# A change to a kernel

A Trainium2 kernel in raw Bass. Each change is traced through the code before it is run; then its result is given, and at the end why.

## The inputs

From the reference program:

~~~python
kernel_name = 'mk_pixart_seq_d2_seqx_r8_73e909'
~~~

The reference program's inputs, by name, type and shape:

~~~text
x: float32 [2, 512, 128]
ctx_1024: float32 [2, 77, 128]
cond_1024: float32 [2, 128]
L0_xcond_ln1_g: float32 [128]
L0_xcond_ln1_b: float32 [128]
L0_xcond_aff1_w: float32 [128, 256]
L0_xcond_aff1_b: float32 [256]
L0_xcond_ln2_g: float32 [128]
L0_xcond_ln2_b: float32 [128]
L0_xcond_aff2_w: float32 [128, 256]
L0_xcond_aff2_b: float32 [256]
L0_xcond_sa_qw: float32 [128, 128]
L0_xcond_sa_qb: float32 [128]
L0_xcond_sa_kw: float32 [128, 128]
L0_xcond_sa_kb: float32 [128]
L0_xcond_sa_vw: float32 [128, 128]
L0_xcond_sa_vb: float32 [128]
L0_xcond_sa_ow: float32 [128, 128]
L0_xcond_sa_ob: float32 [128]
L0_xcond_ca_qw: float32 [128, 128]
L0_xcond_ca_qb: float32 [128]
L0_xcond_ca_kw: float32 [128, 128]
L0_xcond_ca_kb: float32 [128]
L0_xcond_ca_vw: float32 [128, 128]
L0_xcond_ca_vb: float32 [128]
L0_xcond_ca_ow: float32 [128, 128]
L0_xcond_ca_ob: float32 [128]
L0_xcond_ffn_w1: float32 [128, 512]
L0_xcond_ffn_b1: float32 [512]
L0_xcond_ffn_w2: float32 [512, 128]
L0_xcond_ffn_b2: float32 [128]
L1_xcond_ln_gamma: float32 [128]
L1_xcond_ln_beta: float32 [128]
L1_xcond_Wq: float32 [128, 128]
L1_xcond_Wk: float32 [128, 128]
L1_xcond_Wv: float32 [128, 128]
L1_xcond_router_W: float32 [384, 3]
L1_xcond_router_b: float32 [3]
L1_xcond_e_w1: float32 [3, 384, 256]
L1_xcond_e_b1: float32 [3, 256]
L1_xcond_e_w2: float32 [3, 256, 128]
L1_xcond_e_b2: float32 [3, 128]
L1_xcond_gate_w1: float32 [384, 128]
L1_xcond_gate_b1: float32 [128]
L1_xcond_gate_w2: float32 [128, 128]
L1_xcond_gate_b2: float32 [128]
L1_xcond_out_w: float32 [128, 128]
L1_xcond_out_b: float32 [128]
~~~

## The kernel

This version passes the check below. Parts that the changes do not touch are left out, as marked.

~~~python
from contextlib import ExitStack
import concourse.bass as bass
from concourse import mybir
F32 = mybir.dt.float32
BF16 = mybir.dt.bfloat16
ALU = mybir.AluOpType
ACT = mybir.ActivationFunctionType
AX = mybir.AxisListType
B, L, D = 2, 512, 128
H, DH = 16, 8
LC = 77
DFF = 512
P = 128
QT = L // P
E, RH = 3, 256
RC = RH // P
NE = E * RC + 1
NF = DFF // P
EPS = 1e-5
SCALE = 1.0 / (DH ** 0.5)
SCALE1 = D ** -0.5
HEADS = 4
GROUPS = H // HEADS
PARTS = 3
Q_RUNS = [(0, 0, 3), (3, 1, 2), (5, 2, 1)]
K_RUNS = [(5, None, 1), (3, None, 2), (0, None, 3)]
STACK_DMAS = 16 * 3
STRIP_DMAS = 16 * 2
STACK = 6 * DH
STRIP = 64
VECTORS = [("ln1_g", 1), ("ln1_b", 1), ("aff1_b", 2), ("ln2_g", 1), ("ln2_b", 1), ("aff2_b", 2),
# ... lines 32 to 35 left out
EARLY = [("vec", sum(n for _, n in VECTORS)), ("aff1_w", 2 * D), ("sa_qw", D), ("sa_kw", D),
         ("sa_vw", D)]
LATE = [("ctxT", B * LC), ("ca_kw", D), ("ca_vw", D), ("Wk", D), ("WqT", D), ("Wv", D),
# ... lines 39 to 41 left out
def places(fields):
    at, out = 0, {}
    for name, n in fields:
        out[name] = at
        at += n
    return out, at
VEC_AT, _ = places(VECTORS)
EARLY_AT, EARLY_N = places(EARLY)
LATE_AT, LATE_N = places(LATE)
SELF, CROSS = 0, 1
TWO_ONES = 1 + 0x3F80 / 2 ** 23
EVENTS = (4 * QT, 4)
OPENING = 2
LEAD = 8
BLOCKS = [(kind, k) for k in range(H // 4) for kind in ("q", "k")]
BUILT = H // 4
FIRST = 4
K_SLOTS = (0, 1, 2, 0, 1, 0)
Q_SLOTS = (0, 0, 0, 1, 1, 2)
ROUND = (0, 1, "M", "M", 2, "V", 3, "M", "M")
WITH_V = ROUND.index("V")
RING = GROUPS
HIDDEN_RING = (3, 6)
CHUNKS = (NE - 1,) + tuple(range(NE - 1))
def plan():
    steps = []
    units = [(kind, b, g) for kind in (SELF, CROSS) for b in range(B) for g in range(GROUPS)]
    rounds = [(u, kt) for u in units for kt in range(QT if u[0] == SELF else 1)]
    todo = [(u, e) for u in units for e in range(EVENTS[u[0]])]
    due = {}
    reach = 2 * GROUPS
    def maxima(last_unit):
        if todo and units.index(todo[0][0]) < last_unit:
            u, e = todo.pop(0)
            steps.append(("maxima", u, e))
            if e == EVENTS[u[0]] - 1:
                steps.append(("split",) + u)
    def put(n, place, step):
        due.setdefault((n, place), []).append(step)
    fill = [("turn_in",), ("block", 4), ("block", 5), ("block", 6), ("block", 7), ("early_v", 0)]
    later = [("early_q",), ("early_k",), ("early_v", 1)]
    steps.append(("stack0",))
    maxima(1)
    for n in range(EVENTS[SELF] - 1):
        maxima(1)
        if n % 2 and fill:
            steps.append(fill.pop(0))
    maxima(2)
    maxima(2)
    steps.append(later.pop(0))
    steps.append(("mrows",) + units[0])
    for n in range(LEAD - 2):
        maxima(2)
        if n % 2 == 0 and later:
            steps.append(later.pop(0))
    steps.append(("stack1",))
    put(0, len(ROUND) - 1, ("ctx_k",))
    put(1, len(ROUND) - 1, ("ctx_v",))
    put(1, len(ROUND) - 1, ("stack_x",))
    put(3, 0, ("strips_q1",))
    put(7, 0, ("strips_k1",))
    for n, step in ((3, "small_ln"), (4, "small_hidden"), (7, "small_router")):
        put(n, len(ROUND) - 1, (step,))
    put(11, 0, ("strips_x",))
    for n in range(3):
        put(11 + n, len(ROUND) - 1, ("fold", n))
    for n, (unit, kt) in enumerate(rounds):
        kind, b, g = unit
        at = units.index(unit)
        last = kt == (QT if kind == SELF else 1) - 1
        if unit == (CROSS, 1, 0):
            steps.append(("values",) + rounds[n - 1] + (n - 1,))
            chain = [step for where in sorted(due) for step in due[where] if step[0] != "reach"]
            due.clear()
            gather, natural, normalise, turn, project, residual = chain
            def group_maxima():
                for _ in range(EVENTS[CROSS]):
                    maxima(len(units))
            steps.extend([gather, ("xblock", 0), ("xblock", 1), natural, normalise, ("xblock", 2)])
            group_maxima()
            steps.extend([turn, ("xblock", 3)])
            group_maxima()
            steps.extend([project, residual, ("xblock", 4), ("mrows", CROSS, 1, 0), ("xblock", 5), ("norm", 0, 0)])
            group_maxima()
            steps.extend([("mrows", CROSS, 1, 1), ("xblock", 6), ("xblock", 7), ("norm_back", 0, 0)])
            group_maxima()
            for c in range(NF):
                steps.append(("ffn1", 0, c))
                if c < 2:
                    steps.append(("mrows", CROSS, 1, GROUPS - 2 + c))
            for c in range(NF):
                put(n + c // 2, WITH_V - 1 + 2 * (c % 2), ("ffn2", 0, c))
            put(n + 2, 0, ("norm", 1, 0))
            put(n + 3, len(ROUND) - 1, ("norm_back", 1, 0))
        if kind == SELF and kt == 2 and units[at + 1][0] == SELF:
            put(n, WITH_V + 2, ("mrows",) + units[at + 1])
        if unit == (SELF, 1, GROUPS - 1):
            put(n, WITH_V + 2, ("mrows", CROSS, 0, kt))
        if last and g % 2 == 1:
            r = g // 2
            put(n + 1, WITH_V + 1, ("gather", kind, b, r))
            put(n + 2, 0 if kind == SELF else WITH_V + 1, ("natural", kind, b, r))
            put(n + 2, 1 if kind == SELF else WITH_V + 2, ("normalise", kind, b, r))
            if r == 1:
                put(n + 2, WITH_V + 2, ("turn", kind, b))
                put(n + 3, WITH_V - 1, ("project", kind, b))
                put(n + 3, WITH_V, ("residual", kind, b))
                if kind == SELF:
                    put(n + 3, len(ROUND) - 1, ("queries", b))
                    put(n + 4, 1, ("rests", b))
                    put(n + 5, len(ROUND) - 1, ("reach", (3 + b) * GROUPS))
                    if b == 0:
                        put(n + 7, len(ROUND) - 1, ("strips_q",))
        for place, token in enumerate(ROUND):
            for step in due.pop((n, place), []):
                if step[0] == "reach":
                    reach = step[1]
                else:
                    steps.append(step)
            if token == "M":
                maxima(reach)
            elif token == "V" and n and unit != (CROSS, 1, 0):
                steps.append(("values",) + rounds[n - 1] + (n - 1,))
            elif token == "V":
                pass
            else:
                steps.append(("scores", unit, kt, n, token))
                steps.append(("exps", unit, kt, n, token))
    steps += [("values",) + rounds[-1] + (len(rounds) - 1,), ("gather", CROSS, 1, 1)]
    steps += [("context", 0), ("natural", CROSS, 1, 1), ("hidden_x", 0, 0), ("normalise", CROSS, 1, 1)]
    steps += [("turn", CROSS, 1), ("hidden_x", 0, 1), ("context_probs", 0), ("project", CROSS, 1), ("residual", CROSS, 1)]
    steps += [("context_value", 0), ("norm", 0, 1)]
    steps += [("hidden_ev", 0, 0), ("router", 0), ("hidden_ev", 0, 1)]
    steps += hidden(0, 2, 3)
    steps += [("norm_back", 0, 1), ("router_probs", 0)]
    steps += hidden(0, 3, 4) + [("gate", 0)]
    steps += [("ffn1", 1, c) for c in range(NF)]
    steps += hidden(0, 4, 5) + [("expert", 0, 0)]
    steps += [("ffn2", 1, c) for c in range(NF)]
    steps += hidden(0, 5, 6) + [("tanh", 0), ("norm", 1, 1)] + hidden(0, 6, 7)
    steps += [("expert", 0, 1), ("norm_back", 1, 1), ("expert", 0, 2), ("context", 1), ("out", 0)]
    steps += [("hidden_x", 1, c) for c in range(3)] + [("context_probs", 1)]
    steps += [("hidden_x", 1, 3), ("context_value", 1), ("hidden_x", 1, 4), ("hidden_x", 1, 5)]
    steps += [("hidden_ev", 1, 0), ("router", 1), ("hidden_ev", 1, 1), ("hidden_ev", 1, 2), ("router_probs", 1)]
    steps += [("gate", 1), ("hidden_ev", 1, 3), ("expert", 1, 0), ("hidden_ev", 1, 4), ("tanh", 1), ("hidden_x", 1, 6)]
    steps += [("hidden_ev", 1, 5), ("expert", 1, 1), ("hidden_ev", 1, 6), ("expert", 1, 2), ("out", 1)]
    return steps
def hidden(b, first, end):
    return [(half, b, c) for c in range(first, end) for half in ("hidden_x", "hidden_ev")]
def counts(steps):
    seen, out = {}, []
    for s in steps:
        k = s[0]
        out.append(seen.get(k, 0))
        seen[k] = out[-1] + 1
    return out
def block_program(nc, x_nat, x_T, early, late, router_b, rows, out):
    steps = plan()
    nth = counts(steps)
    TURNS = {"mrows": "mT_out", "natural": "o_out", "turn": "oT_out", "project": "x_out",
             "queries": "rest_qx", "ctx_k": "kxf_out", "ctx_v": "v1_out", "small_ln": "ln_copied",
             "small_hidden": "hidden_copied", "small_router": "router_copied", "fold": "fold_out"}
    bank_reader, before = [], ("v_out", 2)
    for st, n in zip(steps, nth):
        bank_reader.append(before)
        if st == ("queries", 0):
            before = ("qxf_out", 1)
        elif st[0] in TURNS:
            before = (TURNS[st[0]], 1 if st[0] == "queries" else n + 1)
    event_at, ev = {}, 0
    for s in steps:
        if s[0] == "maxima":
            event_at[s[1:]] = ev
            ev += 1
# ... lines 216 to 220 left out
    ROUNDS = sum(s[0] == "scores" for s in steps) // HEADS
# ... lines 222 to 225 left out
    with ExitStack() as ctx:
        def sb(name, shape, dt=F32):
            return ctx.enter_context(nc.sbuf_tensor(name, shape, dt))
        def psum(name, shape, dt=F32):
            return ctx.enter_context(nc.psum_tensor(name, shape, dt))
        def sem(name):
            return ctx.enter_context(nc.semaphore(name))
# ... lines 233 to 251 left out
        QS = sb("QS", [P, B, H // 2, L], BF16)
        KS = sb("KS", [P, B, H // 2, L], BF16)
        QX = sb("QX", [P, B, H // 2, L], BF16)
        KX = sb("KX", [P, H // 2, B * LC], BF16)
# ... lines 256 to 265 left out
        VS = sb("VS", [P, B * QT, H, 32])
        VX = sb("VX", [LC, B, H, 32])
        PT = sb("PT", [P, 2, HEADS, L])
# ... lines 269 to 272 left out
        U = sb("U", [P, 2, L])
        rden = sb("rden", [P, 2, QT, 8])
        O = sb("O", [P, QT, D])
        OT = sb("OT", [P, L])
# ... lines 277 to 297 left out
        S = psum("S", [P, 3, 512])
        ST = psum("ST", [P, 3, 512])
        UP = psum("UP", [P, 512])
        MB = psum("MB", [P, 512])
        MB16 = MB[:, :].bitcast(BF16)
        def bank(b, i):
            n = 4 * b + i
            if n < 4:
                return ST[:, n, :] if n < 3 else S[:, 2, :]
            return [S[:, 0, :], S[:, 1, :], UP[:, :], MB[:, :]][n - 4]
        def block_bank(n):
            if n < FIRST:
                return [ST[:, 2, :], S[:, 2, :], ST[:, 0, :], MB[:, :]][n]
            return [ST[:, 1, :], ST[:, 2, :], ST[:, 0, :]][(n - FIRST) % 3]
        def mlp_bank(b, c):
            return S[:, c % 2, :] if b == 0 else bank(b, c)
        def mlp_out_bank(b):
            return S[:, 0, :] if b == 0 else bank(b, 3)
        def eh(b, c):
            return ehf[b][:, c * L:(c + 1) * L]
        def norm_bank(site, b, i):
            return S[:, i, :] if (site, b) == (1, 0) else bank(b, i)
        def hidden_bank(b, c):
            if b == 0:
                return bank(0, c % HIDDEN_RING[0])
            return [bank(1, 0), bank(1, 1), bank(0, 2), bank(0, 3), bank(0, 0), bank(0, 1)][c % HIDDEN_RING[1]]
        def expert_bank(b, e):
            return [bank(0, 3), bank(0, 1), bank(0, 2)][e] if b == 0 else [bank(1, 3), bank(1, 1), bank(0, 2)][e]
        def gate_bank(b):
            return bank(0, 3) if b == 0 else bank(1, 2)
        scr_q = nc.dram_tensor("scr_q", [B + 1, 6, P, L], BF16, kind="Internal").ap()
        scr_k = nc.dram_tensor("scr_k", [B, 6, P, L], BF16, kind="Internal").ap()
        scr_kx = nc.dram_tensor("scr_kx", [6, P, B * LC], BF16, kind="Internal").ap()
        def ve(name, i=0, n=1):
            at = EARLY_AT["vec"] + VEC_AT[name] + i
            return w_early[:, at:at + n]
        def we(name, i=0, n=D):
            at = EARLY_AT[name] + i * D
            return w_early[:, at:at + n]
        def wl(name, i=0, n=D):
            at = LATE_AT[name] + i * D
            return w_late[:, at:at + n]
        names = """ld_x0 ld_x1 ld_early ld_xT ld_late ld_small ident16_set ident_set consts ones_set vs_set late_set zeros_set
            selq_zero selk_zero selq_set selk_set kones_set
            aff_ready aff_out stats_out rstd_in rstd_out bn_out normed_out normT_ready xnT_out0 xnT_out1
            q_ready k_ready v_ready q1_out k1_out v_out q2_out k2_out rest_q rest_k q3_out k3_out
            block_ready block_act block_dve qf_ready qf_out split1
            stack_q0 stack_k0 strips_0 stack_q1 stack_k1 stack_qx0 stack_kx strips_1 strips_qx0 xblock_ready xblock_act
            ctx_ready ctx_v_ready kxf_out split_x strips_kx vx_out kT1_out v1_out
            ln_ready hidden_ready router_ready ln_copied hidden_copied router_copied
            mod_step mod2_step mod2_out small_out
            s_ready max_out mp1 mp2 mparts mrows_ready mT_out mrows_in0 mrows_in1
            st_ready exp_out u_ready u_out nat_ready rden_out o_out turn_ready oT_out
            proj_ready x_out qx_ready qx1_out qxf_out split_qx rest_qx qx2_out qx3_out
            n_ready n_stats n_aggr n_var n_rstd n_normed nT_ready nT_out0 nT_out1
            f_ready f_out f2_ready x3_out l_s_ready l_max l_sub l_exp l_sum l_rec l_p l_pT l_pT_out
            l_ev l_ev_out r_ready r_lg r_mx r_sub r_exp r_sum r_rec r_p
# ... lines 355 to 358 left out
        block = ctx.enter_context(nc.Block())
        def stack(eng, scr, dense, runs, done, parts):
            for at, first, times in runs:
                name, n = parts[times - 1 if first is None else first]
                eng.wait_ge(s[name], n)
                if first is None:
                    src = dense[:, 0:times, :]
                else:
                    src = dense[:, first:first + 1, :].to_broadcast([P, times, dense.shape[2]])
                eng.dma_start(scr[at:at + times].rearrange("i p t -> p i t"), src).then_inc(done, 16)
        def strips(eng, dst, scr, done, k0=0):
            for q in range(2):
                src = scr[:, 64 * q:64 * q + 64, :].rearrange("i (d k) t -> i d k t", d=DH)
                eng.dma_start(dst[STRIP * q:STRIP * q + STACK, k0:, :].rearrange("p k t -> p (k t)"),
                              src[:, :, k0:, :].rearrange("i d k t -> i d (k t)")).then_inc(done, 16)
        @block.sync
        def _(sp):
            sp.dma_start(xn[:, 0:QT, :], x_nat[:, 0:QT, :]).then_inc(s["ld_x0"], 16)
            sp.dma_start(w_early[:, :], early).then_inc(s["ld_early"], 16)
            sp.dma_start(xn[:, QT:B * QT, :], x_nat[:, QT:B * QT, :]).then_inc(s["ld_x1"], 16)
            sp.dma_start(w_late[:, :], late).then_inc(s["ld_late"], 16)
            sp.dma_start(xT[:, :, :], x_T).then_inc(s["ld_xT"], 16)
            sp.dma_start(rb_row[:, :], router_b).then_inc(s["ld_small"], 16)
            sp.dma_start(wide_rows[:, :, :], rows).then_inc(s["ld_small"], 16)
            for i, step in enumerate(steps):
                if step[0] == "mrows":
                    kind, b, g = step[1:]
                    n = nth[i]
                    sp.wait_ge(s["mT_out"], n + 1)
                    dst = QS if kind == SELF else QX
                    for q in range(2):
                        row = STRIP * q + STACK
                        sp.dma_start(dst[row:row + PARTS, b, 2 * g:2 * g + 2, :],
                                     mT[2 * PARTS * q:2 * PARTS * (q + 1), n % 2, :]
                                     ).then_inc(s[f"mrows_in{n % 2}"], 16)
                elif step[0] == "stack1":
                    stack(sp, scr_q[1], part1[:, 0, :, :], Q_RUNS, s["stack_q1"], [("split1", x) for x in (1, 3, 4)])
                    stack(sp, scr_k[1], part1[:, 1, :, :], K_RUNS, s["stack_k1"], [("split1", x) for x in (5, 7, 8)])
                elif step[0] == "strips_q1":
                    sp.wait_ge(s["stack_q1"], STACK_DMAS)
                    strips(sp, QS[:, 1, :, :], scr_q[1], s["strips_1"])
                elif step[0] == "strips_k1":
                    sp.wait_ge(s["late_set"], 1)
                    sp.wait_ge(s["stack_k1"], STACK_DMAS)
                    strips(sp, KS[:, 1, :, :], scr_k[1], s["strips_1"])
                elif step[0] == "stack_x":
                    stack(sp, scr_kx, partx[:, :, :], K_RUNS, s["stack_kx"], [("split_x", x) for x in (1, 3, 4)])
                elif step[0] == "strips_x":
                    sp.wait_ge(s["ones_set"], 2)
                    sp.wait_ge(s["stack_kx"], STACK_DMAS)
                    strips(sp, KX[:, :, :], scr_kx, s["strips_kx"])
            for b in range(B):
                for half in range(2):
                    sp.wait_ge(s["y_out"], 2 * b + half + 1)
                    sp.dma_start(out[b, half * L // 2:(half + 1) * L // 2, :].rearrange("(t p) d -> p t d", p=P),
                                 y[:, b, half * L // 2:(half + 1) * L // 2].rearrange("p (t d) -> p t d", d=D)
                                 ).then_inc(s["stored"], 16)
            sp.wait_ge(s["stored"], 2 * 16 * B)
        @block.gpsimd
        def _(pool):
            g = nc.gpsimd
            def select_ones(t, n, sem, pattern):
                pool.wait_ge(s["zeros_set"], n)
                g.affine_select(out=t, in_=t, compare_op=ALU.not_equal, fill=1.0, base=0, pattern=pattern,
                                channel_multiplier=1).then_inc(sem, 1)
# ... lines 424 to 429 left out
            def ones_columns(t, sem):
                v = t.rearrange("p a (r s j) c -> p (a r) s j c", s=2, j=HEADS)
                for sl in range(2):
                    g.memset(v[:, :, sl, :, 16 * sl + DH], 1.0).then_inc(sem, 1)
# ... lines 434 to 439 left out
            def parts_of(full, dense, sem, n):
                g.tensor_copy(dense[:, 0, :], full).then_inc(sem, 1)
                pool.wait_ge(sem, n + 1)
                g.tensor_tensor(full, full, dense[:, 0, :], ALU.subtract).then_inc(sem, 1)
                pool.wait_ge(sem, n + 2)
                g.tensor_copy(dense[:, 1, :], full).then_inc(sem, 1)
                pool.wait_ge(sem, n + 3)
                g.tensor_tensor(dense[:, 2, :], full, dense[:, 1, :], ALU.subtract).then_inc(sem, 1)
            for i, step in enumerate(steps):
                if step[0] == "split":
                    n = nth[i]
                    sl = n % RING
                    k, b, grp = step[1:]
                    pool.wait_ge(s["max_out"], event_at[(k, b, grp), EVENTS[k] - 1] + 1)
                    if n >= RING:
                        pool.wait_ge(s["mrows_ready"], n - RING + 1)
# ... lines 456 to 462 left out
                elif step[0] == "stack0":
                    stack(g, scr_q[0], part[:, 0, :, :], Q_RUNS, s["stack_q0"], [(x, 1) for x in ("q1_out", "q2_out", "q3_out")])
                    stack(g, scr_k[0], part[:, 1, :, :], K_RUNS, s["stack_k0"], [(x, 1) for x in ("k1_out", "k2_out", "k3_out")])
                    g.memset(KS[:, 0, BUILT:, :].bitcast(F32), TWO_ONES).then_inc(s["ones_set"], 1)
                    g.memset(KX[:, :, :].bitcast(F32), TWO_ONES).then_inc(s["ones_set"], 1)
                    g.memset(VS[:, 0:QT, :, :], 0.0).then_inc(s["vs_set"], 1)
                    pool.wait_ge(s["vs_set"], 1)
                    ones_columns(VS[:, 0:QT, :, :], s["vs_set"])
                    pool.wait_ge(s["ones_set"], 1)
                    pool.wait_ge(s["stack_q0"], STACK_DMAS)
                    strips(g, QS[:, 0, :, :], scr_q[0], s["strips_0"], BUILT)
                    pool.wait_ge(s["stack_k0"], STACK_DMAS)
                    strips(g, KS[:, 0, :, :], scr_k[0], s["strips_0"], BUILT)
                    g.memset(VS[:, QT:, :, :], 0.0).then_inc(s["vs_set"], 1)
                    g.memset(KS[:, 1, :, :].bitcast(F32), TWO_ONES).then_inc(s["late_set"], 1)
                    g.memset(VX[:, :, :, :], 0.0).then_inc(s["late_set"], 1)
                    pool.wait_ge(s["vs_set"], 4)
# ... lines 480 to 485 left out
                    parts_of(qkf[:, j, :], part1[:, j, :, :], s["split1"], 4 * j)
                elif step == ("queries", 0):
                    pool.wait_ge(s["qxf_out"], 1)
                    parts_of(rest[:, 0, :], part[:, 0, :, :], s["split_qx"], 0)
                    stack(g, scr_q[B], part[:, 0, :, :], Q_RUNS, s["stack_qx0"], [("split_qx", x) for x in (1, 3, 4)])
                elif step[0] == "strips_q":
                    m = mrows_nth[SELF, 1, 2]
                    pool.wait_ge(s[f"mrows_in{m % 2}"], 32 * (m // 2 + 1))
                    pool.wait_ge(s["stack_qx0"], STACK_DMAS)
                    strips(g, QX[:, 0, :, :], scr_q[B], s["strips_qx0"])
                elif step[0] == "ctx_k":
                    pool.wait_ge(s["kxf_out"], 1)
                    parts_of(restx[:, :], partx[:, :, :], s["split_x"], 0)
                elif step[0] == "small_router":
                    pool.wait_ge(s["router_copied"], 1)
                    for j in range(2):
                        last = g.tensor_scalar(aff[:, 1, j, :], smalls[:, B * j:B * j + B], ve("aff2_b", j), None, ALU.add)
                    last.then_inc(s["mod2_step"], 1)
                    pool.wait_ge(s["mod2_step"], 1)
# ... lines 505 to 509 left out
                    g.tensor_tensor(csa[:, 0:1], smalls[:, at:at + 1], ve("sa_ob"), ALU.add)
                    g.tensor_tensor(csa[:, 1:2], smalls[:, at + 1:at + 2], ve("ca_ob"), ALU.add)
                    at += 2
                    for b in range(B):
                        hp = smalls[:, at:at + B * NE].rearrange("p (c b) -> p c b", b=B)
                        g.tensor_tensor(hbias[:, 0:NE - 1, b], hp[:, 0:NE - 1, b], ve("e_b1", 0, NE - 1), ALU.add)
                        g.tensor_tensor(hbias[:, NE - 1:NE, b], hp[:, NE - 1:NE, b], ve("gate_b1"), ALU.add)
                    at += B * NE
                    g.tensor_copy(rbias[:, :, :], smalls[:, at:at + B * E].rearrange("p (b e) -> p b e", b=B)).then_inc(s["small_out"], 1)
                elif step[0] == "norm":
                    b = step[2]
                    pool.wait_ge(s["n_var"], nth[i] + 1)
                    g.tensor_tensor(rstd[:, b * QT:(b + 1) * QT], rstd[:, b * QT:(b + 1) * QT],
                                    half[:, b * QT:(b + 1) * QT], ALU.pow).then_inc(s["n_rstd"], 1)
        @block.tensor
        def _(pe):
            mm = nc.tensor.matmul
            pe.wait_ge(s["ld_early"], 16)
            cond = ve("cond", 0, B)
# ... lines 529 to 534 left out
            def warm():
                for _ in range(OPENING):
                    mm(UP[:, :], ident16[:, :], wide, start=True, stop=True)
            warm()
            def turn_in(b, dst):
                for t in range(QT):
                    pe.wait_ge(s["normed_out"], b * QT + t + 1)
                    last = nc.tensor.transpose(dst[:, t * P:(t + 1) * P], normed[:, b * QT + t, :], ident[:, :])
                last.then_inc(s["normT_ready"], 1)
            def project_v(b, dst):
                for t in range(QT):
                    last = mm(dst[:, t * P:(t + 1) * P], xnT[:, b, t * P:(t + 1) * P], we("sa_vw"), start=True, stop=True)
                last.then_inc(s["v_ready"], 1)
            turn_in(0, ST[:, 0, :])
# ... lines 549 to 552 left out
            def block_part(n, p):
                kind, k = BLOCKS[n]
                sel, j = (selq, 0) if kind == "q" else (selk, 1)
                return mm(block_bank(n), sel[:, p, k, :], part[:, j, p, :], start=(p == 0), stop=(p == PARTS - 1))
# ... lines 557 to 559 left out
            for p, (qs, ks) in enumerate((("q1_out", "k1_out"), ("q2_out", "k2_out"), ("q3_out", "k3_out"))):
                for j, done in enumerate((qs, ks)):
                    pe.wait_ge(s[done], 1)
                    for n in range(j, FIRST, 2):
                        last = block_part(n, p)
                        if p == PARTS - 1:
                            last.then_inc(s["block_ready"], 1)
            def maxima(unit, e):
                kind, b, g = unit
                n = event_at[unit, e]
                if n < 3:
                    pe.wait_ge(*((s["rest_q"], 1), (s["rest_k"], 1), (s["block_dve"], 1))[n])
                if kind == SELF and b == 0 and g >= GROUPS // 2:
                    pe.wait_ge(s["strips_0"], 2 * STRIP_DMAS)
                elif kind == SELF and b == 0:
                    pe.wait_ge(s["block_dve"], 1)
                    pe.wait_ge(s["block_act"], 4 * g + 2 * (e // 2 % 2) + 1)
                elif kind == SELF:
                    pe.wait_ge(s["strips_1"], 2 * STRIP_DMAS)
                elif b == 0:
                    pe.wait_ge(s["strips_qx0"], STRIP_DMAS)
                    pe.wait_ge(s["strips_kx"], STRIP_DMAS)
                else:
                    pe.wait_ge(s["xblock_act"], g + 1)
                    pe.wait_ge(s["max_out"], event_at["xblock", 2 * g + 1] + 1)
                if n >= 3:
                    pe.wait_ge(s["max_out"], n - 2)
                p = e % 2
                r = slice(STRIP * p, STRIP * p + STACK)
                if kind == SELF:
                    i, jj = e // 4, e // 2 % 2
                    last = mm(S[:, n % 3, :], QS[r, b, 2 * g + jj, i * P:(i + 1) * P],
                              KS[r, b, 2 * g + jj, :], start=True, stop=True)
                else:
                    for t in range(2):
                        for jj in range(2):
                            q0 = (2 * (e // 2) + t) * P
                            last = mm(S[:, n % 3, (2 * t + jj) * LC:(2 * t + jj + 1) * LC],
                                      QX[r, b, 2 * g + jj, q0:q0 + P], KX[r, 2 * g + jj, b * LC:(b + 1) * LC],
                                      start=True, stop=True)
                last.then_inc(s["s_ready"], 1)
            def scores(unit, kt, n, j):
                kind, b, g = unit
                if n == 0:
                    pe.wait_ge(s["block_act"], len(BLOCKS) - 1)
                if n == CROSS_1:
                    pe.wait_ge(s["xblock_act"], GROUPS)
                m = mrows_nth[unit]
                pe.wait_ge(s[f"mrows_in{m % 2}"], 32 * (m // 2 + 1))
                k = HEADS * n + j
                if k >= 3:
                    pe.wait_ge(s["exp_out"], k - 2)
                r = slice(STRIP * (j % 2), STRIP * (j % 2) + STACK + PARTS)
                block = 2 * g + j // 2
                if kind == SELF:
# ... lines 615 to 619 left out
            def values(unit, kt, n):
# ... lines 621 to 625 left out
                if first:
# ... lines 627 to 630 left out
                    if kind == CROSS:
                        pe.wait_ge(s["vx_out"], 2)
                        if b == 1:
                            pe.wait_ge(s["xblock_act"], GROUPS)
                pe.wait_ge(s["exp_out"], HEADS * (n + 1))
                for j in range(HEADS):
# ... lines 637 to 644 left out
            for i, step in enumerate(steps):
# ... lines 646 to 663 left out
                elif kind == "xblock":
# ... lines 665 to 669 left out
                    else:
# ... lines 671 to 675 left out
                        else:
                            pe.wait_ge(s["xblock_act"], k // 2 - 1)
                    for p, out in enumerate(("qx1_out", "qx2_out", "qx3_out")):
                        if k == 0:
                            pe.wait_ge(s[out], 1)
                        last = mm(dst, selq[:, p, k, :], part[:, 0, p, :], start=(p == 0), stop=(p == PARTS - 1))
                    last.then_inc(s[done], 1)
                elif kind == "turn_in":
                    turn_in(1, UP[:, :])
# ... lines 685 to 763 left out
                elif kind == "norm":
                    site, b = step[1:]
                    if site == 0:
                        pe.wait_ge(s["x_out"], residual_nth[CROSS, b] + 1)
                        if b == 0:
                            pe.wait_ge(s["exp_out"], HEADS * CROSS_1)
# ... lines 770 to 782 left out
                elif kind == "ffn1":
                    b, c = step[1:]
                    if c == 0:
                        pe.wait_ge(s[f"nT_out{b}"], 1)
                        if b == 0:
                            pe.wait_ge(s["max_out"], len(event_at))
                    elif b == 0 and c >= 2:
                        pe.wait_ge(s["f_out"], c - 1)
# ... lines 791 to 855 left out
        def _(act):
            a = nc.scalar.activation
            def first_part(ps, bias, dense, out_sem):
                a(dense, ps, ACT.Identity, bias=bias).then_inc(out_sem, 1)
# ... lines 860 to 867 left out
            def values_out(b, ps):
                act.wait_ge(s["v_ready"], b + 1)
                act.wait_ge(s["vs_set"], 3 * b + 3)
                dst = VS[:, b * QT:(b + 1) * QT, :, :].rearrange("p a (r s j) c -> p (a r) s j c", s=2, j=HEADS)
                src = ps.rearrange("p (ar s j d) -> p ar s j d", s=2, j=HEADS, d=DH)
                for sl in range(2):
                    nc.scalar.copy(dst[:, :, sl, :, 16 * sl:16 * sl + DH], src[:, :, sl, :, :]).then_inc(s["v_out"], 1)
            act.wait_ge(s["q_ready"], 1)
            first_part(S[:, 0, :], ve("sa_qb"), part[:, 0, 0, :], s["q1_out"])
# ... lines 877 to 882 left out
            def block_out(n, ready):
                kind, k = BLOCKS[n]
                act.wait_ge(s["block_ready"], ready)
                if kind == "q":
                    a(QS[:, 0, k, :], block_bank(n), ACT.Identity).then_inc(s["block_act"], 1)
                else:
                    a(KS[:, 0, k, :], block_bank(n), ACT.Identity, bias=kones[:, :]).then_inc(s["block_act"], 1)
            block_out(0, 1)
            block_out(2, 2)
            act.wait_ge(s["kones_set"], 1)
            block_out(3, 4)
            for i, step in enumerate(steps):
# ... lines 895 to 905 left out
                elif kind == "xblock" and step[1] % 2 == 0:
                    k = step[1]
                    act.wait_ge(s["xblock_ready"], k // 2 + 1)
                    nc.scalar.copy(QX[:, 1, k, :], ST[:, 2, :] if k // 2 % 2 == 0 else UP[:, :]).then_inc(s["xblock_act"], 1)
                elif kind == "turn_in":
                    act.wait_ge(s["normT_ready"], 2)
# ... lines 912 to 923 left out
                elif kind == "ctx_v":
# ... lines 925 to 928 left out
                    for sl in range(2):
                        nc.scalar.copy(dst[:, :, sl, :, 16 * sl:16 * sl + DH], src[:, :, sl, :, :]).then_inc(s["vx_out"], 1)
                    nc.scalar.copy(v1[:, :, :], MB[0:LC, B * D:2 * B * D].rearrange("p (b d) -> p b d", b=B)).then_inc(s["v1_out"], 1)
                elif kind == "small_ln":
# ... lines 933 to 959 left out
                elif kind == "queries":
# ... lines 961 to 964 left out
                    else:
                        act.wait_ge(s["stack_qx0"], STACK_DMAS)
                        first_part(MB[:, :], ve("ca_qb"), part[:, 0, 0, :], s["qx1_out"])
                elif kind == "norm_back":
# ... lines 969 to 976 left out
                elif kind == "ffn1":
                    b, c = step[1:]
                    act.wait_ge(s["f_ready"], b * NF + c + 1)
                    a(hT[:, b, c, :], mlp_bank(b, c), ACT.Gelu, bias=ve("ffn_b1", c)).then_inc(s["f_out"], 1)
                elif kind == "context":
                    b = step[1]
                    act.wait_ge(s["l_sub"], b + 1)
                    a(s1[:, b, :, :], s1[:, b, :, :], ACT.Exp, scale=SCALE1).then_inc(s["l_exp"], 1)
                elif kind == "context_probs":
                    b = step[1]
                    act.wait_ge(s["l_pT"], b + 1)
                    nc.scalar.copy(p1T[:, b, :], bank(b, 3)[0:LC, :]).then_inc(s["l_pT_out"], 1)
                elif kind == "context_value":
                    b = step[1]
                    act.wait_ge(s["l_ev"], b + 1)
# ... lines 992 to 996 left out
                elif kind == "hidden_ev":
                    b, at = step[1:]
                    c = CHUNKS[at]
                    act.wait_ge(s["e_ready"], nth[i] + 1)
                    a(eh(b, c), hidden_bank(b, at), ACT.Silu, bias=hbias[:, c, b:b + 1]).then_inc(s["e_out"], 1)
                elif kind == "fold" and step[1] < 2:
                    at, n = 4 * step[1], min(4, E * RC - 4 * step[1]) * D
                    act.wait_ge(s["fold_ready"], step[1] + 1)
                    nc.scalar.copy(wl("e_w2", at, n), MB[:, 0:n]).then_inc(s["fold_out"], 1)
                elif kind == "norm" and step[1] == 1:
                    b = step[2]
                    act.wait_ge(s["n_stats"], nth[i] + 1)
                    nc.scalar.copy(xn[:, b * QT:(b + 1) * QT, :], norm_bank(1, b, 0).rearrange("p (t d) -> p t d", d=D)).then_inc(s["x3_nat"], 1)
                elif kind == "tanh":
                    b = step[1]
                    act.wait_ge(s["gate_sum"], b + 1)
                    a(gT[:, b, :], gT[:, b, :], ACT.Tanh, scale=0.5).then_inc(s["gate_out"], 1)
        @block.vector
        def _(dve):
# ... lines 1016 to 1019 left out
            for slot, p in enumerate(Q_SLOTS):
                v.tensor_copy(slot_of(selq, p, slot), dense_columns(ident16)).then_inc(s["selq_set"], 1)
            v.tensor_reduce(kones[:, :], ident16[:, :].rearrange("p (q c) -> p q c", q=2)[:, :, STACK:STACK + PARTS],
                            AX.XY, ALU.add).then_inc(s["kones_set"], 1)
            def moments_in(b):
                dve.wait_ge(s[f"ld_x{b}"], 16)
                for t in range(b * QT, (b + 1) * QT):
                    v.bn_stats(stats[:, t, :], xn[:, t, :]).then_inc(s["bn_out"], 1)
                for t in range(b * QT, (b + 1) * QT):
                    dve.wait_ge(s["bn_out"], t + 1)
                    last = v.bn_aggr(mv[:, t, :], stats[:, t, :])
                last.then_inc(s["stats_out"], 1)
                dve.wait_ge(s["stats_out"], b + 1)
                v.tensor_scalar(rstd[:, b * QT:(b + 1) * QT], mv[:, b * QT:(b + 1) * QT, 1], EPS, None, ALU.add).then_inc(s["rstd_in"], 1)
            def normalise_in(b):
                dve.wait_ge(s["rstd_out"], b + 1)
                for t in range(b * QT, (b + 1) * QT):
                    v.tensor_scalar(normed[:, t, :], xn[:, t, :], mv[:, t, 0:1], rstd[:, t:t + 1],
                                    ALU.subtract, ALU.mult).then_inc(s["normed_out"], 1)
# ... lines 1039 to 1043 left out
            def later_parts(ps, bias, dense, rem, n, outs):
                first, r, second, third = [s[x] for x in outs]
                dve.wait_ge(first, n)
                v.scalar_tensor_tensor(rem, ps, bias, dense[:, 0, :], ALU.add, ALU.subtract).then_inc(r, 1)
                dve.wait_ge(r, n)
                v.tensor_copy(dense[:, 1, :], rem).then_inc(second, 1)
                dve.wait_ge(second, n)
                v.tensor_tensor(dense[:, 2, :], rem, dense[:, 1, :], ALU.subtract).then_inc(third, 1)
# ... lines 1052 to 1060 left out
            dve.wait_ge(s["kones_set"], 1)
            v.tensor_scalar(KS[:, 0, 0, :], block_bank(1), kones[:, :], None, ALU.add).then_inc(s["block_dve"], 1)
            for i, step in enumerate(steps):
                kind = step[0]
                if kind == "maxima":
# ... lines 1066 to 1072 left out
                    else:
                        c = 2 * (e // 2)
                        v.tensor_reduce(negm[:, slot, c:c + 2, e % 2, :],
                                        S[:, n % 3, 0:4 * LC].rearrange("p (t jj k) -> p t jj k", t=2, jj=2), AX.X,
                                        ALU.max, negate=True).then_inc(s["max_out"], 1)
                elif kind == "xblock" and step[1] % 2:
                    n = event_at[step]
                    dve.wait_ge(s["s_ready"], n + 1)
                    v.tensor_copy(QX[:, 1, step[1], :], S[:, n % 3, :]).then_inc(s["max_out"], 1)
                elif kind == "normalise":
                    n = nth[i]
# ... lines 1084 to 1087 left out
                    dve.wait_ge(s["rden_out"], n + 1)
                    if r == 0 and n >= 2:
                        dve.wait_ge(s["turn_ready"], n // 2)
                    for sl in range(2):
# ... lines 1092 to 1098 left out
                    n = nth[i]
                    dve.wait_ge(s["proj_ready"], n + 1)
                    if n == 0:
                        dve.wait_ge(s["ld_xT"], 16)
                        dve.wait_ge(s["small_out"], 1)
                    v.scalar_tensor_tensor(xT[:, b, :], MB[:, :], csa[:, k:k + 1], xT[:, b, :], ALU.add, ALU.add).then_inc(s["x_out"], 1)
                elif step == ("rests", 1):
                    later_parts(MB[:, :], ve("ca_qb"), part[:, 0, :, :], rest[:, 0, :], 1,
                                ("qx1_out", "rest_qx", "qx2_out", "qx3_out"))
                elif kind == "norm":
                    site, b = step[1:]
                    n = nth[i]
                    dve.wait_ge(s["n_ready"], n + 1)
                    for t in range(QT):
                        last = v.bn_stats(stats[:, b * QT + t, :], norm_bank(site, b, 0)[:, t * P:(t + 1) * P])
                    last.then_inc(s["n_stats"], 1)
                    dve.wait_ge(s["n_stats"], n + 1)
                    for t in range(QT):
                        last = v.bn_aggr(mv[:, b * QT + t, :], stats[:, b * QT + t, :])
                    last.then_inc(s["n_aggr"], 1)
                    dve.wait_ge(s["n_aggr"], n + 1)
                    v.tensor_scalar(rstd[:, b * QT:(b + 1) * QT], mv[:, b * QT:(b + 1) * QT, 1], EPS, None, ALU.add).then_inc(s["n_var"], 1)
                elif kind == "norm_back":
                    site, b = step[1:]
                    dve.wait_ge(s["n_rstd"], norm_nth[site, b] + 1)
                    if site:
                        dve.wait_ge(s["x3_nat"], b + 1)
                    for t in range(QT):
                        k = b * QT + t
                        src = xn[:, k, :] if site else norm_bank(site, b, 0)[:, t * P:(t + 1) * P]
                        last = v.tensor_scalar(normed[:, k, :], src, mv[:, k, 0:1],
                                               rstd[:, k:k + 1], ALU.subtract, ALU.mult)
                    last.then_inc(s["n_normed"], 1)
                elif kind == "ffn2" and step[2] == NF - 1:
                    b = step[1]
                    dve.wait_ge(s["f2_ready"], b + 1)
                    v.scalar_tensor_tensor(xT[:, b, :], mlp_out_bank(b), ve("ffn_b2"), xT[:, b, :], ALU.add, ALU.add).then_inc(s["x3_out"], 1)
                elif kind == "context":
                    b = step[1]
                    sc = bank(b, 2)[:, 0:QT * LC].rearrange("p (t k) -> p t k", t=QT)
# ... lines 1139 to 1208 left out
def e_w1(wl, c, part):
    if c == E * RC:
        return wl("gate_w1", part)
    return wl("e_w1", (part * E + c // RC) * RC + c % RC)
def router_w(w_late, part):
    at = LATE_AT["router_W"] + part * E
    return w_late[:, at:at + E]
def slot_of(sel, p, slot):
    return sel[:, p, :, :].rearrange("p k (q c) -> p k q c", q=2)[:, :, :, slot * DH:(slot + 1) * DH]
def dense_columns(ident16):
    return ident16[:, :].rearrange("p (q d k) -> p k q d", q=2, d=DH)
def last_round(steps, gather):
    _, kind, b, r = gather
    return max(s[3] for s in steps if s[0] == "values" and s[1] == (kind, b, 2 * r + 1))
def modulation(dve, v, s, aff, lnA, lnB, ps, ve, site, bias, g, bb, out_sem):
    for i in range(2):
        last = v.tensor_scalar(aff[:, site, i, :], ps[:, B * i:B * i + B], ve(bias, i), None, ALU.add)
    last.then_inc(s["mod_step"], 1)
    dve.wait_ge(s["mod_step"], 2 * site + 1)
    v.tensor_scalar(lnA[:, site, :], aff[:, site, 0, :], ve(g), None, ALU.mult)
    v.tensor_scalar(lnB[:, site, :], aff[:, site, 0, :], ve(bb), None, ALU.mult).then_inc(s["mod_step"], 1)
    dve.wait_ge(s["mod_step"], 2 * site + 2)
    v.tensor_tensor(lnB[:, site, :], lnB[:, site, :], aff[:, site, 1, :], ALU.add).then_inc(out_sem, 1)
def kernel(**inputs):
# ... lines 1233 to 1243 left out
    def wide(w):
        n = w.shape[0] // P
        return w.reshape(n, P, -1).transpose(1, 0, 2).reshape(P, -1)
# ... lines 1247 to 1261 left out
    args = [nc.dram_tensor(k, v.shape, mybir.dt.from_np(v.dtype), kind="ExternalInput").ap() for k, v in feeds.items()]
    out = nc.dram_tensor("out_T", (B, L, D), F32, kind="ExternalOutput").ap()
# ... lines 1264 to 1267 left out
~~~

## The check

Each version is built for the chip and then run in the instruction-level simulator with its race detector on. The run must end, and the outputs must be finite and agree with the reference within bounds. A version can fail by a data race, a semaphore race, a deadlock, NaN or inf, wrong values, a read of memory that it has not written, or a refusal by the build. The simulator fills memory that was never written with NaN and refuses most reads of bytes that still belong to an earlier tile.

## Change 1, to the kernel above

~~~diff
--- before.py
+++ after.py
@@ -98,8 +98,8 @@
     put(0, len(ROUND) - 1, ("ctx_k",))
     put(1, len(ROUND) - 1, ("ctx_v",))
     put(1, len(ROUND) - 1, ("stack_x",))
-    put(3, 0, ("strips_q1",))
-    put(7, 0, ("strips_k1",))
+    put(3, 0, ("strips1", 0))
+    put(7, 0, ("strips1", 1))
     for n, step in ((3, "small_ln"), (4, "small_hidden"), (7, "small_router")):
         put(n, len(ROUND) - 1, (step,))
     put(11, 0, ("strips_x",))
@@ -123,8 +123,11 @@
             group_maxima()
             steps.extend([project, residual, ("xblock", 4), ("mrows", CROSS, 1, 0), ("xblock", 5), ("norm", 0, 0)])
             group_maxima()
-            steps.extend([("mrows", CROSS, 1, 1), ("xblock", 6), ("xblock", 7), ("norm_back", 0, 0)])
-            group_maxima()
+            steps.extend([("moments", 0, 0), ("mrows", CROSS, 1, 1), ("xblock", 6), ("xblock", 7), ("centre", 0, 0)])
+            for _ in range(EVENTS[CROSS] - 1):
+                maxima(len(units))
+            steps.append(("norm_back", 0, 0))
+            maxima(len(units))
             for c in range(NF):
                 steps.append(("ffn1", 0, c))
                 if c < 2:
@@ -132,7 +135,9 @@
             for c in range(NF):
                 put(n + c // 2, WITH_V - 1 + 2 * (c % 2), ("ffn2", 0, c))
             put(n + 2, 0, ("norm", 1, 0))
-            put(n + 3, len(ROUND) - 1, ("norm_back", 1, 0))
+            put(n + 2, 0, ("moments", 1, 0))
+            put(n + 3, 4, ("centre", 1, 0))
+            put(n + 3, 4, ("norm_back", 1, 0))
         if kind == SELF and kt == 2 and units[at + 1][0] == SELF:
             put(n, WITH_V + 2, ("mrows",) + units[at + 1])
         if unit == (SELF, 1, GROUPS - 1):
@@ -170,16 +175,16 @@
     steps += [("values",) + rounds[-1] + (len(rounds) - 1,), ("gather", CROSS, 1, 1)]
     steps += [("context", 0), ("natural", CROSS, 1, 1), ("hidden_x", 0, 0), ("normalise", CROSS, 1, 1)]
     steps += [("turn", CROSS, 1), ("hidden_x", 0, 1), ("context_probs", 0), ("project", CROSS, 1), ("residual", CROSS, 1)]
-    steps += [("context_value", 0), ("norm", 0, 1)]
+    steps += [("context_value", 0), ("norm", 0, 1), ("moments", 0, 1)]
     steps += [("hidden_ev", 0, 0), ("router", 0), ("hidden_ev", 0, 1)]
     steps += hidden(0, 2, 3)
-    steps += [("norm_back", 0, 1), ("router_probs", 0)]
+    steps += [("centre", 0, 1), ("norm_back", 0, 1), ("router_probs", 0)]
     steps += hidden(0, 3, 4) + [("gate", 0)]
     steps += [("ffn1", 1, c) for c in range(NF)]
     steps += hidden(0, 4, 5) + [("expert", 0, 0)]
     steps += [("ffn2", 1, c) for c in range(NF)]
-    steps += hidden(0, 5, 6) + [("tanh", 0), ("norm", 1, 1)] + hidden(0, 6, 7)
-    steps += [("expert", 0, 1), ("norm_back", 1, 1), ("expert", 0, 2), ("context", 1), ("out", 0)]
+    steps += hidden(0, 5, 6) + [("tanh", 0), ("norm", 1, 1), ("moments", 1, 1)] + hidden(0, 6, 7)
+    steps += [("expert", 0, 1), ("centre", 1, 1), ("expert", 0, 2), ("norm_back", 1, 1), ("context", 1), ("out", 0)]
     steps += [("hidden_x", 1, c) for c in range(3)] + [("context_probs", 1)]
     steps += [("hidden_x", 1, 3), ("context_value", 1), ("hidden_x", 1, 4), ("hidden_x", 1, 5)]
     steps += [("hidden_ev", 1, 0), ("router", 1), ("hidden_ev", 1, 1), ("hidden_ev", 1, 2), ("router_probs", 1)]
@@ -366,11 +371,11 @@
                 else:
                     src = dense[:, first:first + 1, :].to_broadcast([P, times, dense.shape[2]])
                 eng.dma_start(scr[at:at + times].rearrange("i p t -> p i t"), src).then_inc(done, 16)
-        def strips(eng, dst, scr, done, k0=0):
+        def strips(eng, dst, scr, done, k0=0, k1=H // 2):
             for q in range(2):
                 src = scr[:, 64 * q:64 * q + 64, :].rearrange("i (d k) t -> i d k t", d=DH)
-                eng.dma_start(dst[STRIP * q:STRIP * q + STACK, k0:, :].rearrange("p k t -> p (k t)"),
-                              src[:, :, k0:, :].rearrange("i d k t -> i d (k t)")).then_inc(done, 16)
+                eng.dma_start(dst[STRIP * q:STRIP * q + STACK, k0:k1, :].rearrange("p k t -> p (k t)"),
+                              src[:, :, k0:k1, :].rearrange("i d k t -> i d (k t)")).then_inc(done, 16)
         @block.sync
         def _(sp):
             sp.dma_start(xn[:, 0:QT, :], x_nat[:, 0:QT, :]).then_inc(s["ld_x0"], 16)
@@ -394,13 +399,13 @@
                 elif step[0] == "stack1":
                     stack(sp, scr_q[1], part1[:, 0, :, :], Q_RUNS, s["stack_q1"], [("split1", x) for x in (1, 3, 4)])
                     stack(sp, scr_k[1], part1[:, 1, :, :], K_RUNS, s["stack_k1"], [("split1", x) for x in (5, 7, 8)])
-                elif step[0] == "strips_q1":
+                elif step[0] == "strips1":
+                    k = step[1] * GROUPS
                     sp.wait_ge(s["stack_q1"], STACK_DMAS)
-                    strips(sp, QS[:, 1, :, :], scr_q[1], s["strips_1"])
-                elif step[0] == "strips_k1":
+                    strips(sp, QS[:, 1, :, :], scr_q[1], s["strips_1"], k, k + GROUPS)
                     sp.wait_ge(s["late_set"], 1)
                     sp.wait_ge(s["stack_k1"], STACK_DMAS)
-                    strips(sp, KS[:, 1, :, :], scr_k[1], s["strips_1"])
+                    strips(sp, KS[:, 1, :, :], scr_k[1], s["strips_1"], k, k + GROUPS)
                 elif step[0] == "stack_x":
                     stack(sp, scr_kx, partx[:, :, :], K_RUNS, s["stack_kx"], [("split_x", x) for x in (1, 3, 4)])
                 elif step[0] == "strips_x":
@@ -492,7 +497,8 @@
                     m = mrows_nth[SELF, 1, 2]
                     pool.wait_ge(s[f"mrows_in{m % 2}"], 32 * (m // 2 + 1))
                     pool.wait_ge(s["stack_qx0"], STACK_DMAS)
-                    strips(g, QX[:, 0, :, :], scr_q[B], s["strips_qx0"])
+                    for k in (0, GROUPS):
+                        strips(g, QX[:, 0, :, :], scr_q[B], s["strips_qx0"], k, k + GROUPS)
                 elif step[0] == "ctx_k":
                     pool.wait_ge(s["kxf_out"], 1)
                     parts_of(restx[:, :], partx[:, :, :], s["split_x"], 0)
@@ -516,7 +522,7 @@
                         g.tensor_tensor(hbias[:, NE - 1:NE, b], hp[:, NE - 1:NE, b], ve("gate_b1"), ALU.add)
                     at += B * NE
                     g.tensor_copy(rbias[:, :, :], smalls[:, at:at + B * E].rearrange("p (b e) -> p b e", b=B)).then_inc(s["small_out"], 1)
-                elif step[0] == "norm":
+                elif step[0] == "moments":
                     b = step[2]
                     pool.wait_ge(s["n_var"], nth[i] + 1)
                     g.tensor_tensor(rstd[:, b * QT:(b + 1) * QT], rstd[:, b * QT:(b + 1) * QT],
@@ -575,9 +581,9 @@
                     pe.wait_ge(s["block_dve"], 1)
                     pe.wait_ge(s["block_act"], 4 * g + 2 * (e // 2 % 2) + 1)
                 elif kind == SELF:
-                    pe.wait_ge(s["strips_1"], 2 * STRIP_DMAS)
+                    pe.wait_ge(s["strips_1"], 2 * STRIP_DMAS * (g // 2 + 1))
                 elif b == 0:
-                    pe.wait_ge(s["strips_qx0"], STRIP_DMAS)
+                    pe.wait_ge(s["strips_qx0"], STRIP_DMAS * (g // 2 + 1))
                     pe.wait_ge(s["strips_kx"], STRIP_DMAS)
                 else:
                     pe.wait_ge(s["xblock_act"], g + 1)
@@ -1003,7 +1009,7 @@
                     at, n = 4 * step[1], min(4, E * RC - 4 * step[1]) * D
                     act.wait_ge(s["fold_ready"], step[1] + 1)
                     nc.scalar.copy(wl("e_w2", at, n), MB[:, 0:n]).then_inc(s["fold_out"], 1)
-                elif kind == "norm" and step[1] == 1:
+                elif kind == "moments" and step[1] == 1:
                     b = step[2]
                     act.wait_ge(s["n_stats"], nth[i] + 1)
                     nc.scalar.copy(xn[:, b * QT:(b + 1) * QT, :], norm_bank(1, b, 0).rearrange("p (t d) -> p t d", d=D)).then_inc(s["x3_nat"], 1)
@@ -1105,7 +1111,7 @@
                 elif step == ("rests", 1):
                     later_parts(MB[:, :], ve("ca_qb"), part[:, 0, :, :], rest[:, 0, :], 1,
                                 ("qx1_out", "rest_qx", "qx2_out", "qx3_out"))
-                elif kind == "norm":
+                elif kind == "moments":
                     site, b = step[1:]
                     n = nth[i]
                     dve.wait_ge(s["n_ready"], n + 1)
@@ -1118,7 +1124,7 @@
                     last.then_inc(s["n_aggr"], 1)
                     dve.wait_ge(s["n_aggr"], n + 1)
                     v.tensor_scalar(rstd[:, b * QT:(b + 1) * QT], mv[:, b * QT:(b + 1) * QT, 1], EPS, None, ALU.add).then_inc(s["n_var"], 1)
-                elif kind == "norm_back":
+                elif kind == "centre":
                     site, b = step[1:]
                     dve.wait_ge(s["n_rstd"], norm_nth[site, b] + 1)
                     if site:
~~~

### Trace

1. The hunks, in order.
   - `plan()`: `strips_q1`/`strips_k1` at rounds 3 and 7 become `("strips1", 0)` and `("strips1", 1)`.
   - `plan()`, head of (CROSS,1,0): adds `moments` and `centre`, and moves `norm_back` behind three of four maxima.
   - `plan()`, site (1,0): `moments` joins `norm` at n+2. `centre` and `norm_back` sit at n+3 place 4 (were place 8).
   - Tail: `moments` and `centre` are added, and `norm_back(1,1)` follows `expert(0,2)`.
   - `strips()` gains `k1=H // 2` = 8.
   - SP `strips1`: Q and K halves of `QS[:,1]`, `KS[:,1]`, semaphore `strips_1`.
   - Pool `strips_q`: two calls on `QX[:,0]`, semaphore `strips_qx0`.
   - Pool: pow moves from `norm` to `moments`.
   - PE `maxima`: thresholds on `strips_1` and `strips_qx0` depend on `g // 2`.
   - ACT: copy to `xn` moves to `moments`.
   - DVE: statistics move to `moments`, normalisation to `centre`.

2. Slicing in `strips`. `k = step[1] * GROUPS` gives k0:k1 = 0:4 and 4:8. Unit g reads blocks 2g and 2g+1, so g = 0,1 use blocks 0..3 and g = 2,3 use 4..7, matching `g // 2`. Source and destination are cut by the same k0:k1, with 48 partitions outermost on the destination as before. Default callers get 8. Partitions 0..47 and 64..111 are the same. The data placement is right.

3. Counts. One `strips` call is two DMAs of 16, thus 32 = STRIP_DMAS. A `strips1` step makes two calls, 64, and both steps make 128. PE waits for 64 when g is 0 or 1 and for 128 when g is 2 or 3. For `strips_qx0` the calls give 32 and 64, and PE waits for 32 and 64. Every threshold is reachable, so there is no hang from totals.

4. Are the K strips issued too early at round 3? They wait `late_set` for 1 and `stack_k1` for 48. Pool raises `late_set` inside `stack0`, after the `KS[:, 1]` memset. `stack1` precedes round 0 on SP. `split1` is raised by Pool work (the surrounding lines are partly left out) that belongs to opening steps. SP then reaches the later `mrows`; nothing printed makes those producers need SP's later work. This closes by the retained waits.

5. Can the wait for 64 on `strips_1` be met by increments other than those of the first step? Ordering on SP:
   - At round 3 it issues Q half 0 (two DMAs) and K half 0 (two DMAs).
   - Between them and round 7 comes `mrows` of (SELF,0,2) at round 6, since kt == 2 there. Its wait is `mT_out`, raised after maxima of (SELF,0,2), which for g >= 2, b = 0 wait on `strips_0`.
   - At round 7 it waits `stack_q1`, `late_set` and `stack_k1`, all already satisfied, and issues four more DMAs on `strips_1`.
   No line between the two steps waits on `strips_1`.

6. When does PE wait? The opening does 16 maxima for unit 0 and 8 for unit 1 (two plus LEAD-2 = 6). Each round has four "M" tokens, so event 24+4n opens round n. Unit (SELF,1,0) starts at SELF event 64, reached at n = 10. PE's 64 wait therefore comes at its round 10, by which SP may already have passed round 7. The second set is not gated by PE's wait on the first.

7. Values by hand. Eight DMAs may be in flight, each contributing up to 16. Suppose the last DMA of the first set (K, q = 1) has 15 of 16 landed: 63. One engine completion of the Q DMA in the second set makes 64, and PE reads `KS[r, 1, 0, :]` while a share of the first set has not landed. The Trainium skill's DMA page says this directly: two DMAs in flight sharing one semaphore can pass an intermediate wait before the earlier one has landed, and completion is not FIFO per issuing engine. The former code waited for 64 of 64, where every increment is needed; the new one waits for 64 of 128. The suspicion holds.

8. `strips_qx0` has it in sharper form. Pool issues `for k in (0, GROUPS): strips(...)` back to back, four DMAs, with no wait between. For g = 0 or 1 PE waits 32 of a possible 64, so any two of the four DMAs can meet it. The old line waited 32 of 32.

9. Does the passing code have intermediate waits on a DMA semaphore? `mrows_in{n % 2}` waits `32 * (m // 2 + 1)`, but is split by parity over two semaphores. The matching producer order for the same parity involves lines left out. `strips_0` waits 64 of 64, `stack_*` 48 of 48, and `ld_small` has two DMAs. The split into parities and the `ld_x0`/`ld_x1` pair agree with the rule of step 7, not against it.

10. Norm pipeline. `norm` order is (0,0), (1,0), (0,1), (1,1), and `moments` follows the same order, so `nth[i]` is 0..3 and the Pool wait `n_var >= nth + 1` matches the DVE increments. `norm_nth` is built in lines left out, apparently from `norm`, whose order is unchanged.

11. Site (0,0): DVE runs `moments`, xblock 7, `centre`, then three maxima. PE does xblocks 6 and 7, three maxima, then its `norm_back`. `centre` precedes `norm_back` in the list at all four sites. DVE needs `n_rstd` from Pool, which needs only `n_var`. Three maxima plus one is four, so `todo` is consumed as before. No cycle shows.

12. Site (1,0): `moments` at n+2 place 0 follows `norm`. ACT copies `S[:, 0]` after `n_stats`, so it does not meet DVE's statistics reads, and `centre` waits `x3_nat`. `norm_back` moves ahead of scores 2 and of `values`. The `ffn2(0, c)` steps ended at n+1, and scores are gated by `exp_out`. The PE body of `norm_back` is left out; nothing printed conflicts.

13. The (CROSS,1,0) chain still unpacks six entries, since `strips1` entries were popped at rounds 3 and 7 and the new `put` calls come after `due.clear()`. Tail: `centre(1,1)` before `expert(0,2)` before `norm_back(1,1)`; `bank(1,0)` is S[:,0] and `expert_bank(0,2)` is ST[:,2], which are different banks.

14. Weighing. The norm reordering appears sound on the printed lines. The decisive fault is that PE takes intermediate thresholds on `strips_1` and `strips_qx0` while later DMAs on the same semaphore are unordered with those waits. The first met is `strips_1 >= 64` at round 10, then `strips_qx0 >= 32`. The data read early would be a consequence, but the wait that several increments can meet is the first thing the race detector would report. The forecast is a semaphore race.

Verdict before the run: it fails with a semaphore race (chance of passing: 8 in 100).

### Result

The version failed with a semaphore race.

~~~text
SemaphoreRace: PE (I-948) waits for semaphore $153 strips_1 >= 64, which can be met by SP (I-84) (incremented it to 16), SP (I-85) (incremented it to 32), SP (I-88) (incremented it to 48), SP (I-89) (incremented it to 64) and also by SP (I-94) (incremented it to 80), SP (I-95) (incremented it to 96), SP (I-98) (incremented it to 112), SP (I-99) (incremented it to 128): on hardware the wait may pass after either.
~~~

## Trying a fix

Steps 5 and 7 found it: PE (I-948) wants 64 on `strips_1`, and SP's I-94, I-95, I-98 and I-99 are unordered with it. SP must see 64 before its second set. Step 8's slip in `strips_qx0` needs the same wait; no new semaphore is spent.

~~~diff
--- before.py
+++ after.py
@@ -402,4 +402,6 @@
                 elif step[0] == "strips1":
                     k = step[1] * GROUPS
+                    if step[1]:
+                        sp.wait_ge(s["strips_1"], 2 * STRIP_DMAS)
                     sp.wait_ge(s["stack_q1"], STACK_DMAS)
                     strips(sp, QS[:, 1, :, :], scr_q[1], s["strips_1"], k, k + GROUPS)
@@ -500,4 +502,5 @@
                     for k in (0, GROUPS):
                         strips(g, QX[:, 0, :, :], scr_q[B], s["strips_qx0"], k, k + GROUPS)
+                        pool.wait_ge(s["strips_qx0"], STRIP_DMAS * (k // GROUPS + 1))
                 elif step[0] == "ctx_k":
                     pool.wait_ge(s["kxf_out"], 1)
~~~

The later increments now follow the increments that the 64 and 32 thresholds count, so they cannot stand in for them. The added waits are met by DMAs already issued by the waiting engine, so they close no cycle; totals stay 128 and 64. What remains is a second fault hidden by the first: `norm_back(1, 0)` moved before `values`, and its PE body and its bank are left out. Chance of passing: 77 in 100.

The patched version passed the check.

The run confirms that both waits satisfy the simulator; the patched version was not run on a chip. The SP wait and Pool's wait for 32 cure the fault. Pool's second wait, for 64, orders nothing the fault needs and could be dropped: it holds Pool's later work until all four DMAs land. The overlap of the two halves' DMAs is given up on both semaphores. The `strips_qx0` hunk was not tested alone. The run reported no second fault, so the one that the try placed at `norm_back(1, 0)` did not show; its PE body is left out, so the printed lines alone do not rule it out.

## Why change 1 failed

Where a wait counts DMA increments, an increment that it does not count is safe only when ordered after that wait or after the increments that it does count. The rule follows from how the waits are checked, and the Trainium skill's DMA page gives its ground: two DMAs in flight on one semaphore can fill a count before the earlier has landed. Before the change PE waited for the whole total on both semaphores, so every increment was needed. A chip could be harmed too: PE could read strips that have not landed. That harm was not run.

The trace in hindsight. The forecast was right. Steps 3, 5, 6 and 7 decided it and hold. Step 8's second case was reported by no run; the patched version mends it as well, so its run does not show whether it would have been reported. The patched version keeps the `moments`, `centre` and `norm_back` moves and the slicing, so the doubts left open in steps 4, 10 and 12, which rested partly on left-out lines (the lines just before the `parts_of` call on `split1`, the building of `norm_nth`, PE's `norm_back` body), are settled for the simulator's check only.

To carry over. When a batch of DMAs is split so that a consumer can start on the first part, check whether the later DMAs' increments on the same semaphore are ordered after the intermediate wait, or after the increments that it counts. If they are ordered after neither, give each part its own semaphore, waited at its full total, or issue the next part only after the first part's count has been reached or after the consumer's wait has passed.
